# A change to a kernel

A Trainium2 kernel in raw Bass. Each change is traced through the code before it is run; then its result is given, and at the end why.

## The inputs

The reference program's inputs, by name, type and shape:

~~~text
x: float32 [8, 112, 512]
ctx_2048: float32 [8, 375, 512]
mask_BxS2_ik0: int32 [8, 375]
L0_xattn_ln1_w: float32 [512]
L0_xattn_ln1_b: float32 [512]
L0_xattn_ln2_w: float32 [512]
L0_xattn_ln2_b: float32 [512]
L0_xattn_maa_x: float32 [512]
L0_xattn_maa_w1: float32 [512, 160]
L0_xattn_maa_w2: float32 [5, 32, 512]
L0_xattn_maa_stack: float32 [5, 512]
L0_xattn_time_decay: float32 [512]
L0_xattn_decay_w1: float32 [512, 64]
L0_xattn_decay_w2: float32 [64, 512]
L0_xattn_faaaa: float32 [32, 16]
L0_xattn_Wr: float32 [512, 512]
L0_xattn_Wk: float32 [512, 512]
L0_xattn_Wv: float32 [512, 512]
L0_xattn_Wg: float32 [512, 512]
L0_xattn_Wo: float32 [512, 512]
L0_xattn_gn_w: float32 [512]
L0_xattn_gn_b: float32 [512]
L0_xattn_ffn_maa_k: float32 [512]
L0_xattn_ffn_maa_r: float32 [512]
L0_xattn_ffn_Wk: float32 [512, 512]
L0_xattn_ffn_Wr: float32 [512, 512]
L0_xattn_ffn_Wv: float32 [512, 512]
L1_xattn_ln1_scale: float32 [512]
L1_xattn_ln1_offset: float32 [512]
L1_xattn_wq1: float32 [512, 2048]
L1_xattn_bq1: float32 [2048]
L1_xattn_wk1: float32 [512, 2048]
L1_xattn_bk1: float32 [2048]
L1_xattn_wv1: float32 [512, 2048]
L1_xattn_bv1: float32 [2048]
L1_xattn_wo1: float32 [2048, 512]
L1_xattn_bo1: float32 [512]
L1_xattn_bias_k1: float32 [1, 1, 16, 128]
L1_xattn_bias_v1: float32 [1, 1, 16, 128]
L1_xattn_ln2_scale: float32 [512]
L1_xattn_ln2_offset: float32 [512]
L1_xattn_wq2: float32 [512, 2048]
L1_xattn_bq2: float32 [2048]
L1_xattn_wk2: float32 [512, 2048]
L1_xattn_bk2: float32 [2048]
L1_xattn_wv2: float32 [512, 2048]
L1_xattn_bv2: float32 [2048]
L1_xattn_wo2: float32 [2048, 512]
L1_xattn_bo2: float32 [512]
L1_xattn_bias_k2: float32 [1, 1, 16, 128]
L1_xattn_bias_v2: float32 [1, 1, 16, 128]
L1_xattn_ln_mlp_scale: float32 [512]
L1_xattn_ln_mlp_offset: float32 [512]
L1_xattn_w_fc1: float32 [512, 2048]
L1_xattn_b_fc1: float32 [2048]
L1_xattn_w_fc2: float32 [2048, 512]
L1_xattn_b_fc2: float32 [512]
L2_xattn_q_w: float32 [512, 512]
L2_xattn_q_b: float32 [512]
L2_xattn_kv_w: float32 [512, 1024]
L2_xattn_kv_b: float32 [1024]
L2_xattn_out_w: float32 [512, 512]
L2_xattn_out_b: float32 [512]
L2_xattn_postnorm_w: float32 [512]
L2_xattn_mlp_w1: float32 [512, 2048]
L2_xattn_mlp_b1: float32 [2048]
L2_xattn_mlp_w2: float32 [2048, 512]
L2_xattn_mlp_b2: float32 [512]
L3_xattn_w_q: float32 [512, 512]
L3_xattn_w_k: float32 [512, 512]
L3_xattn_w_v: float32 [512, 512]
L3_xattn_w_o: float32 [512, 512]
L3_xattn_alpha: float32 []
~~~

## The kernel

This version passes the check below. Parts that the changes do not touch are left out, as marked.

~~~python
from contextlib import ExitStack
import numpy as np
import concourse.bass as bass
from concourse import mybir
F32 = mybir.dt.float32
F32R = mybir.dt.float32r
I32 = mybir.dt.int32
ACT = mybir.ActivationFunctionType
ALU = mybir.AluOpType
AX = mybir.AxisListType
P = 128
B, T, D = 8, 112, 512
S = 375
SP = S + 1
C = D // P
NT = B * T
HALF = NT // 2
HB = B // 2
H0, S0 = 32, 16
HK, G = 4, 4
# ... lines 21 to 25 left out
SCALE1 = 128.0 ** -0.5
# ... lines 27 to 51 left out
def build(nc, x_in, ctx_in, ctxT_in, prev_in, s0_in, mask_in, w_in, vec_in, rows_in, bv_in,
# ... lines 53 to 57 left out
    class Engine:
        def __init__(self, eng, name):
            self.eng, self.sem, self.count, self.seen = eng, sem(name), 0, {}
        def wait(self, *tokens):
            for token in tokens:
                if token is None:
                    continue
                if isinstance(token, list):
                    self.wait(*token)
                    continue
                s, n = token
                if self.seen.get(s.name, 0) < n:
                    self.eng.wait_ge(s, n)
                    self.seen[s.name] = n
        def done(self, instruction):
            self.count += 1
            instruction.then_inc(self.sem, 1)
            return (self.sem, self.count)
        def last(self):
            return (self.sem, self.count) if self.count else None
    pe = Engine(nc.tensor, "pe_done")
# ... lines 79 to 85 left out
        def start(self, dst, src, *after):
            sp.wait((self.sem, self.count) if self.count else None, *after)
            sp.eng.dma_start(dst, src).then_inc(self.sem, 16)
            self.count += 16
            return (self.sem, self.count)
# ... lines 91 to 103 left out
    X = sb("residual", [T, B, D])
    Hh = sb("act_hi", [P, C, NT], F32R)
    Hl = sb("act_lo", [P, C, NT], F32R)
# ... lines 107 to 109 left out
    mv = sb("mean_var", [T, HB, 2])
    rstd = sb("rstd", [T, HB, 2])
    minus_half = sb("minus_half", [T, HB])
    Z = sb("normalised", [T, D])
    row = sb("bias_row", [T, D])
    bank = [stack.enter_context(nc.psum_tensor(f"bank{i}", [P, 512], F32)) for i in range(8)]
    def V(name, i, n=P):
        return vec[0:n, VEC_AT[name][0] + i:VEC_AT[name][0] + i + 1]
    class Ring:
        def __init__(self, banks):
            self.banks, self.free, self.at = banks, {b: None for b in banks}, 0
        def take(self):
            i = self.banks[self.at % len(self.banks)]
            self.at += 1
            pe.wait(self.free[i])
            return i
# ... lines 126 to 146 left out
    def feed_weights():
        n = w_state["split"]
        if n == len(ORDER) or n >= NSLOT and (n - NSLOT) not in w_free:
            return
        slot, free = n % NSLOT, w_free.get(n - NSLOT)
        act.wait(w_state["loaded"], free)
        his, los = [], []
        for c in range(0, C, 2):
            his.append(act.done(nc.scalar.copy(Wh[:, slot, c:c + 2, :], Wraw[:, c:c + 2, :])))
        pool.wait(w_state["loaded"], free)
        for i, c in enumerate(range(0, C, 2)):
            pool.wait(his[i])
            los.append(pool.done(nc.gpsimd.tensor_tensor(
                Wl[:, slot, c:c + 2, :], Wraw[:, c:c + 2, :], Wh[:, slot, c:c + 2, :].bitcast(F32),
                ALU.subtract)))
        w_ready[n] = his + los
        w_state["raw_free"] = his + los
        w_state["split"] += 1
        stage_next_weight()
    w_state["use"] = 0
    class Weight:
# ... lines 168 to 172 left out
        def need(self):
            while w_state["split"] <= self.n:
                feed_weights()
            pe.wait(w_ready[self.n])
        def block(self, c, a, n):
            return Wh[:, self.slot, c, a:a + n], Wl[:, self.slot, c, a:a + n]
        def give_up(self):
            w_free[self.n] = [pe.last()]
    def mm3(dst, left, right, first, last):
        nc.tensor.matmul(dst, left[0], right[0], start=first, stop=False)
        nc.tensor.matmul(dst, left[0], right[1], start=False, stop=False)
        return nc.tensor.matmul(dst, left[1], right[0], start=False, stop=last)
    def split_psum(src, hi, lo, ready, free=(), bias=None):
        act.wait(ready, *free)
        if bias is None:
            t_hi = act.done(nc.scalar.copy(hi, src))
        else:
            t_hi = act.done(nc.scalar.activation(hi, src, ACT.Identity, bias=bias))
        dve.wait(ready, t_hi, *free)
        if bias is None:
            t_lo = dve.done(nc.vector.tensor_tensor(lo, src, hi.bitcast(F32), ALU.subtract))
        else:
            t_lo = dve.done(nc.vector.scalar_tensor_tensor(
                out=lo, in0=src, scalar=bias, in1=hi.bitcast(F32), op0=ALU.add, op1=ALU.subtract))
        return [t_hi, t_lo]
    def split_sbuf(src, hi, lo, ready, free=()):
        act.wait(ready, *free)
        t_hi = act.done(nc.scalar.copy(hi, src))
        pool.wait(ready, t_hi, *free)
        t_lo = pool.done(nc.gpsimd.tensor_tensor(lo, src, hi.bitcast(F32), ALU.subtract))
        return [t_hi, t_lo]
    def inverse_root(n, src, eps, ready):
        dve.wait(ready)
        t = dve.done(nc.vector.tensor_scalar(rstd[:, 0:n, 1], src, eps, None, ALU.add))
        pool.wait(t)
        return pool.done(nc.gpsimd.tensor_tensor(rstd[:, 0:n, 0], rstd[:, 0:n, 1], minus_half[:, 0:n], ALU.pow))
    def moments(srcs, ready):
        for k, src in enumerate(srcs):
            dve.wait(ready[k])
            t = dve.done(nc.vector.bn_stats(stats[:, k, :], src))
        for k, src in enumerate(srcs):
            dve.wait(t)
            t = dve.done(nc.vector.bn_aggr(mv[:, k, :], stats[:, k, :]))
        return inverse_root(len(srcs), mv[:, 0:len(srcs), 1], 1e-5, t)
    def turn(ring, z, ready):
        i = ring.take()
        pe.wait(ready)
        for c in range(C):
            m = nc.tensor.transpose(bank[i][:, c * T:(c + 1) * T], z[:, c * P:(c + 1) * P], ident[0:T, 0:T])
        return i, pe.done(m)
    z_read = [None]
    def normalised_turn(ring, src, k, t_root):
        dve.wait(t_root, z_read[0])
# ... lines 226 to 237 stand in the diff
                ts.append(act.done(nc.scalar.activation(at, at, ACT.Identity, scale=V(scale, c), bias=V(offset, c))))
            cols = slice(b * T, (b + 1) * T)
# ... lines 240 to 248 stand in the diff
    phase.append(ExitStack())
    stack.enter_context(phase[-1])
    ring = Ring([0, 1, 2, 3, 4, 5])
    y_banks = [6, 7]
    xn = sb("xn", [P, C, HB, T + 1])
    sx = sb("sx", [P, C, HB, T])
    tmp = sb("tmp", [P, 2, HB, T + 1])
    mx = sb("mx", [P, 2, HB, T])
    x5 = sb("x5", [P, 2, HB, T])
# ... lines 258 to 267 left out
    s0 = sb("s0", [P, C, S0, B])
# ... lines 269 to 277 left out
    AB = [ab2[:, 0], ab2[:, 1], tmp[:, 0], tmp[:, 1]]
    YB = [yb2[:, 0], yb2[:, 1], x5[:, 0], x5[:, 1]]
    NB = 4
    c0 = sem("const0")
    n = 0
    for dst, src in ((prev[:], prev_in), (maa_w1[:], maa_w1_in), (maa_w2[:], maa_w2_in[0:P]),
                     (maa_w24[:], maa_w2_in[P:P + 32]), (dec_w1[:], dec_w1_in), (dec_w2[:], dec_w2_in),
                     (heads[:], heads_in), (place[:], place_in), (pick_in[:], pick_in_dram), (s0[:], s0_in)):
        nc.sync.dma_start(dst, src).then_inc(c0, 16)
        n += 16
    consts0 = (c0, n)
# ... lines 289 to 293 left out
    Xs = [([Hh[:, c, k * HALF:(k + 1) * HALF] for c in range(C)], [Hl[:, c, k * HALF:(k + 1) * HALF] for c in range(C)])
# ... lines 295 to 298 left out
    scratch = {"tmp": [None, None], "x5": [None, None], "mx": [None, None]}
    t_prep = {}
    def prepare(half):
        b0 = half * HB
        t_xn, t_sx = [], []
        got = t_prep[half] = {"xn": t_xn, "sx": t_sx}
        def first():
            got["root"] = moments([X[:, b0 + k, :] for k in range(HB)], [constants] * HB)
        def norm(k):
            i, t, _ = normalised_turn(ring, X[:, b0 + k, :], k, got["root"])
            act.wait(t, last_mix)
            ts = [act.done(nc.scalar.activation(xn[:, c, k, 1:T + 1], bank[i][:, c * T:(c + 1) * T], ACT.Identity,
                                                scale=V("ln1_w", c), bias=V("ln1_b", c))) for c in range(C)]
            ring.free[i] = ts
            t_xn.extend(ts)
        def shift():
            act.wait(consts0, last_mix)
            t_xn.append(act.done(nc.scalar.copy(xn[:, :, :, 0], prev[:, 1, :, b0:b0 + HB])))
            pool.wait(t_xn, last_mix)
            for c in range(C):
                t_sx.append(pool.done(nc.gpsimd.tensor_tensor(sx[:, c], xn[:, c, :, 0:T], xn[:, c, :, 1:T + 1],
                                                              ALU.subtract)))
        def low_rank():
            i1, i2 = ring.take(), ring.take()
            pe.wait(consts0)
            for c in range(C):
                dve.wait(t_xn, t_sx[c], scratch["mx"][c % 2])
                t = dve.done(nc.vector.scalar_tensor_tensor(out=mx[:, c % 2], in0=sx[:, c], scalar=V("maa_x", c),
                                                            in1=xn[:, c, :, 1:T + 1], op0=ALU.mult, op1=ALU.add))
                pe.wait(t)
                nc.tensor.matmul(bank[i1][:, 0:HALF], maa_w1[:, c, 0:P], flat(mx[:, c % 2]), start=c == 0, stop=c == C - 1)
                scratch["mx"][c % 2] = pe.done(nc.tensor.matmul(
                    bank[i2][0:32, 0:HALF], maa_w1[:, c, P:160], flat(mx[:, c % 2]), start=c == 0, stop=c == C - 1))
            act.wait(scratch["mx"][1], last_mix)
            got["th"] = [act.done(nc.scalar.activation(th[:], bank[i1][:, 0:HALF], ACT.Tanh)),
                         act.done(nc.scalar.activation(th4[:], bank[i2][0:32, 0:HALF], ACT.Tanh))]
            ring.free[i1] = ring.free[i2] = got["th"]
        return [first, lambda: norm(0), lambda: norm(1), lambda: norm(2), lambda: norm(3), shift, low_rank]
    def mixed(half, j, k):
        got = t_prep[half]
        out_t = []
        pe.wait(got["th"])
        for c in range(C):
            i = ring.take()
            if j < 4:
                left, right = maa_w2[32 * j:32 * j + 32, c * P:(c + 1) * P], th[32 * j:32 * j + 32, :]
            else:
                left, right = maa_w24[:, c * P:(c + 1) * P], th4[:]
            t = pe.done(nc.tensor.matmul(bank[i][:, 0:HALF], left, right, start=True, stop=True))
            s = c % 2
            dve.wait(t, scratch["tmp"][s], got["sx"])
            t = dve.done(nc.vector.scalar_tensor_tensor(
# ... lines 351 to 358 stand in the diff
            out_t.append(ts)
        return out_t
    def project_block(weight, o, k, t_in):
        i = ring.take()
        for c in range(C):
            pe.wait(t_in[c])
            m = mm3(bank[i][:, 0:HALF], weight.block(c, o * P, P), (Xs[k][0][c], Xs[k][1][c]), c == 0, c == C - 1)
        xs_read[k] = t = pe.done(m)
        return i, t
    first_steps = prepare(0)
    first_steps[0]()
    feed_weights()
    for f in first_steps[1:]:
        f()
    dve.wait(consts0)
# ... lines 374 to 380 stand in the diff
        b0 = half * HB
        t_in1 = mixed(half, 1, 0)
        feed_weights()
        t_in0 = mixed(half, 0, 1)
        i = ring.take()
        for c in range(C):
            pe.wait(t_in1[c])
            nc.tensor.matmul(bank[i][0:64, 0:HALF], dec_w1[:, c, :], Xs[0][0][c].bitcast(F32), start=c == 0, stop=False)
# ... lines 389 to 391 left out
        ring.free[i] = t_thd = act.done(nc.scalar.activation(thd[:], bank[i][0:64, 0:HALF], ACT.Tanh))
        t_in3 = mixed(half, 3, 0)
        feed_weights()
        pe.wait(t_thd)
        t_w = []
        for c in range(C):
            i = ring.take()
# ... lines 399 to 401 left out
            ring.free[i] = t = act.done(nc.scalar.activation(
                inner, by_batch(bank[i][:, 0:HALF]), ACT.Exp, bias=V("time_decay", c)))
            act.wait(t)
            t_w.append(act.done(nc.scalar.activation(inner, inner, ACT.Exp, scale=-1.0)))
        t_k, t_r, t_v = [], [], []
        wk = Weight("k")
        wk.need()
        for o in range(C):
            i, t = project_block(wk, o, 1, t_in0)
            act.wait(t)
            ring.free[i] = t = act.done(nc.scalar.copy(flat(kT[:, o]), bank[i][:, 0:HALF]))
            t_k.append(t)
        wk.give_up()
        feed_weights()
# ... lines 416 to 418 left out
        for o in range(C):
            i, t = project_block(wr, o, 0, t_in3)
            act.wait(t)
            ring.free[i] = t = act.done(nc.scalar.copy(flat(rT[:, o]), bank[i][:, 0:HALF]))
            t_r.append(t)
        wr.give_up()
        feed_weights()
        wv = Weight("v")
        wv.need()
        for o in range(C):
# ... lines 429 to 431 left out
            t_v.append(ts)
        wv.give_up()
        feed_weights()
        t_in4 = mixed(half, 4, 1)
        last_mix = [pool.last(), pe.last(), dve.last()]
        t_att = []
        for o in range(C):
            s = o % 2
            dve.wait(t_k[o], t_r[o], t_v[o], scratch["tmp"][s], scratch["x5"][s], att_read)
# ... lines 441 to 444 left out
            scratch["tmp"][s] = t = pe.done(nc.tensor.matmul(bank[i][:, 0:HALF], heads[:], tmp[:, s, :, 0:T], start=True, stop=True))
            dve.wait(t)
            t1 = dve.done(nc.vector.tensor_tensor(flat(att[:, o]), bank[i][:, 0:HALF], vh[o].bitcast(F32), ALU.mult))
            ring.free[i] = t2 = dve.done(nc.vector.tensor_tensor(flat(x5[:, s]), bank[i][:, 0:HALF], vl[o].bitcast(F32), ALU.mult))
            dve.wait(t1, t2)
            t_att.append(dve.done(nc.vector.tensor_tensor(flat(att[:, o]), flat(att[:, o]), flat(x5[:, s]), ALU.add)))
            scratch["x5"][s] = t_att[-1]
        ab_free[2:4], yb_free[2:4] = scratch["tmp"], scratch["x5"]
# ... lines 453 to 456 left out
        steps = [(o, d) for o in range(C) for d in range(S0)]
        picked = {}
        var_read = [None, None]
        def spread(n):
            if n < len(steps):
                o, d = steps[n]
                i = pick_ring.take()
                pe.wait(t_v[o], t_pick_made)
                nc.tensor.matmul(bank[i][:, 0:HALF], pick[:, d, :], vh[o], start=True, stop=False)
                picked[n] = i, pe.done(nc.tensor.matmul(bank[i][:, 0:HALF], pick[:, d, :], vl[o], start=False, stop=True))
        def sum_rows(n, t):
            o, d = steps[n]
# ... lines 469 to 472 left out
            yb_free[n % NB] = t = pe.done(nc.tensor.matmul(
                bank[j][:, 0:HALF], place[:, S0 - 1 - d:S0 - 1 - d + P], flat(YB[n % NB]),
                start=d == 0, stop=d == S0 - 1))
            if d == S0 - 1:
                dve.wait(t, t_att[o])
                ring.free[j] = t_att[o] = dve.done(nc.vector.tensor_tensor(
                    flat(att[:, o]), bank[j][:, 0:HALF], flat(att[:, o]), ALU.add))
# ... lines 480 to 484 left out
        def centre(o):
            i = ring.take()
# ... lines 487 to 489 left out
            ring.free[i] = t_c[o] = dve.done(nc.vector.scalar_tensor_tensor(
                out=flat(att[:, o]), in0=bank[i][:, 0:HALF], scalar=-1.0 / S0, in1=flat(att[:, o]),
                op0=ALU.mult, op1=ALU.add))
        def variance(o):
            s = o % 2
            pool.wait(t_c[o], scratch["mx"][s])
            t = pool.done(nc.gpsimd.tensor_tensor(flat(mx[:, s]), flat(att[:, o]), flat(att[:, o]), ALU.mult))
            i = ring.take()
            pe.wait(t)
            scratch["mx"][s] = t = pe.done(nc.tensor.matmul(bank[i][:, 0:HALF], heads[:], flat(mx[:, s]), start=True, stop=True))
            dve.wait(t, t_y_of[o])
            ring.free[i] = t_c[o] = dve.done(nc.vector.tensor_scalar(flat(rT[:, o]), bank[i][:, 0:HALF], 1.0 / S0, 1e-5,
                                                                     ALU.mult, ALU.add))
        prep = prepare(1) if half == 0 else []
        ahead, lag = 3, 2
# ... lines 505 to 522 stand in the diff
            sums.append((n, t))
            if len(sums) > lag:
                sum_rows(*sums.pop(0))
            if o > 0 and d == 4:
                gate(o - 1)
            if o > 0 and d == 7:
                centre(o - 1)
            if o > 0 and d == 10:
                variance(o - 1)
            if prep and d in (2, 12):
                prep.pop(0)()
            if n in (20, 40):
                feed_weights()
        for x in sums:
            sum_rows(*x)
        ring.banks = [0, 1, 2, 3, 4, 5]
        gate(C - 1)
        wg.give_up()
        centre(C - 1)
        variance(C - 1)
        scratch["tmp"], scratch["x5"] = ab_free[2:4], yb_free[2:4]
# ... lines 544 to 546 left out
        t_root = []
        for o in range(C):
            act.wait(t_c[o])
            t_root.append(act.done(nc.scalar.activation(flat(rT[:, o]), flat(rT[:, o]), ACT.Sqrt)))
        for o in range(C):
            dve.wait(t_root[o])
            t = dve.done(nc.vector.reciprocal(flat(rT[:, o]), flat(rT[:, o])))
            dve.wait(t)
            t = dve.done(nc.vector.scalar_tensor_tensor(out=flat(att[:, o]), in0=flat(att[:, o]), scalar=V("gn_w", o),
                                                        in1=flat(rT[:, o]), op0=ALU.mult, op1=ALU.mult))
            dve.wait(t, t_g[o])
            t = dve.done(nc.vector.scalar_tensor_tensor(out=flat(att[:, o]), in0=flat(att[:, o]), scalar=V("gn_b", o),
                                                        in1=flat(kT[:, o]), op0=ALU.add, op1=ALU.mult))
            t_gn.append(split_sbuf(flat(att[:, o]), Xs[0][0][o], Xs[0][1][o], t, [pe.last()]))
        att_read = t_gn
        wo = Weight("o")
        wo.need()
        for i4 in range(HB):
            i = ring.take()
            for c in range(C):
                pe.wait(t_gn[c])
                m = mm3(bank[i][0:T, :], (Xs[0][0][c][:, i4 * T:(i4 + 1) * T], Xs[0][1][c][:, i4 * T:(i4 + 1) * T]),
                        wo.block(c, 0, D), c == 0, c == C - 1)
            xs_read[0] = t = pe.done(m)
            dve.wait(t)
            ring.free[i] = dve.done(nc.vector.tensor_tensor(X[:, b0 + i4, :], bank[i][0:T, :], X[:, b0 + i4, :], ALU.add))
        wo.give_up()
        feed_weights()
    new_phase()
    ring = Ring(list(range(8)))
    xn = sb("xn1", [P, C, B, T + 1])
# ... lines 578 to 586 left out
    t_row = load_row("bo1")
    t_xn, t_sx = {}, {}
    act.wait(t_prev)
    t_p = act.done(nc.scalar.copy(xn[:, :, :, 0], prev[:, 0, :, :]))
    xm_free = [None, None]
    n_xm = 0
    def ffn_norm(half):
        bs = range(half * HB, half * HB + HB)
        t_root = moments([X[:, b, :] for b in bs], [None] * HB)
        ts = [t_p]
        for k, b in enumerate(bs):
            i, t, _ = normalised_turn(ring, X[:, b, :], k, t_root)
            act.wait(t)
            for c in range(C):
                ring.free[i] = t = act.done(nc.scalar.activation(
                    xn[:, c, b, 1:T + 1], bank[i][:, c * T:(c + 1) * T], ACT.Identity, scale=V("ln2_w", c),
                    bias=V("ln2_b", c)))
# ... lines 604 to 610 left out
    def ffn_mix(name, half, hi, lo):
        nonlocal n_xm
        ts = []
        for c in range(C):
            s = n_xm % 2
            n_xm += 1
            bs = slice(half * HB, half * HB + HB)
            dve.wait(t_sx[half, c], t_xn[half], xm_free[s])
            t = dve.done(nc.vector.scalar_tensor_tensor(out=xm[:, s], in0=sx[:, c, bs], scalar=V(name, c),
                                                        in1=xn[:, c, bs, 1:T + 1], op0=ALU.mult, op1=ALU.add))
            cols = slice(half * HALF, (half + 1) * HALF)
            xm_free[s] = split_sbuf(flat(xm[:, s]), hi[:, c, cols], lo[:, c, cols], t)
            ts.append(xm_free[s])
# ... lines 624 to 630 left out
    def receptance(half, t_in):
        wr.need()
        for b in range(half * HB, half * HB + HB):
            i = ring.take()
            for c in range(C):
                pe.wait(t_in[c])
                m = mm3(bank[i][0:T, :], (kh[:, c, b * T:(b + 1) * T], kl[:, c, b * T:(b + 1) * T]), wr.block(c, 0, D),
# ... lines 638 to 641 left out
        return pe.last()
    def ffn_keys(half, kh_free):
        nonlocal n_xm
        wk.need()
        cols = slice(half * HALF, (half + 1) * HALF)
        for o in range(C):
            i = ring.take()
            for c in range(C):
                pe.wait(t_km[half][c])
                m = mm3(bank[i][:, 0:HALF], wk.block(c, o * P, P), (Hh[:, c, cols], Hl[:, c, cols]), c == 0, c == C - 1)
# ... lines 652 to 657 left out
            t = dve.done(nc.vector.tensor_tensor(flat(xm[:, s]), flat(xm[:, s]), flat(xm[:, s]), ALU.mult))
            t_kk[half, o] = xm_free[s] = split_sbuf(flat(xm[:, s]), kh[:, o, cols], kl[:, o, cols], t, [kh_free])
    ffn_norm(0)
    t_r0 = ffn_mix("ffn_maa_r", 0, kh, kl)
    t_km[0] = ffn_mix("ffn_maa_k", 0, Hh, Hl)
# ... lines 663 to 665 left out
    t_km[1] = ffn_mix("ffn_maa_k", 1, Hh, Hl)
    feed_weights()
    ffn_keys(0, r0_read)
    r1_read = receptance(1, t_r1)
    wr.give_up()
    ffn_keys(1, r1_read)
    wk.give_up()
    wv.need()
    ft = [None, None]
# ... lines 675 to 680 stand in the diff
            pe.wait(t_kk[b // HB, c])
            m = mm3(bank[i][0:T, :], (kh[:, c, b * T:(b + 1) * T], kl[:, c, b * T:(b + 1) * T]), wv.block(c, 0, D),
                    c == 0, c == C - 1)
        t = pe.done(m)
        dve.wait(t, t_rr[b], ft[b % 2])
# ... lines 686 to 697 stand in the diff
    cxl = sb("ctx_lo", [P, 2, C, SP], F32R)
    qg = sb("q_group", [P, HK, NT])
    qh = sb("q_hi", [P, HK, T], F32R)
    ql = sb("q_lo", [P, HK, T], F32R)
    Kh = sb("K_hi", [P, HK, SP], F32R)
    Kl = sb("K_lo", [P, HK, SP], F32R)
    Vt = sb("V", [P, 3, D])
    Pm = sb("probs", [T, HK, SP])
    PT = sb("probs_T", [P, HK, 3, T])
    oh = sb("o_hi", [P, HK, T], F32R)
    ol = sb("o_lo", [P, HK, T], F32R)
    bv = sb("v_bias", [P, 2, D])
    mxs = sb("max", [T, HK])
    nb = sb("minus_max", [T, HK])
    ssum = sb("sum", [T, HK])
    rsum = sb("inv_sum", [T, HK])
    ctx_stream = Stream("ctx_loaded")
    bv_stream = Stream("bv_loaded")
    units = [(layer, g, b) for layer in (1, 2) for g in range(G) for b in range(B)]
# ... lines 717 to 723 left out
    def split_ctx(n):
        if n < len(units):
            s = n % 2
            ts = []
            for c in range(0, C, 2):
                ts += split_sbuf(ctx_raw[:, c:c + 2, :], cxh[:, s, c:c + 2, :], cxl[:, s, c:c + 2, :],
                                 ctx_loaded[0], [cx_free[s]])
            cx_ready[s] = ctx_raw_free[0] = ts
# ... lines 732 to 739 stand in the diff
        t_pt = []
        def transposes(h):
            i = work.take()
            pe.wait(t_p[h])
            for j, (k0, kn) in enumerate(KTILES):
                m = nc.tensor.transpose(bank[i][0:kn, j * T:(j + 1) * T], Pm[:, h, k0:k0 + kn], ident[0:T, 0:T])
            t = pe.done(m)
            e, f = (act, nc.scalar.copy) if h % 2 else (dve, nc.vector.tensor_copy)
            e.wait(t, free["PT"])
            work.free[i] = t2 = e.done(f(PT[:, h].rearrange("p j t -> p (j t)"), bank[i][:, 0:3 * T]))
            t_pt.append(t2)
            if h == HK - 1:
                free["P"] = t
        def values():
            i = work.take()
            pe.wait(t_pt, t_vs)
            for h in range(HK):
                for j, (k0, kn) in enumerate(KTILES):
# ... lines 758 to 760 left out
            free["V"] = free["PT"] = t
            ts = split_psum(bank[i][:, 0:HK * T], oh[:].rearrange("p h t -> p (h t)"),
                            ol[:].rearrange("p h t -> p (h t)"), t, [free["o"]])
            work.free[i] = ts
            u["t_o"] = ts
        def outputs():
            i = work.take()
            wo_block.need()
            pe.wait(u["t_o"])
            for h in range(HK):
                m = mm3(bank[i][0:T, :], (oh[:, h, :], ol[:, h, :]), wo_block.block(h, 0, D), h == 0, h == HK - 1)
            free["o"] = t = pe.done(m)
            dve.wait(t, t_x[b])
# ... lines 774 to 786 stand in the diff
            wk = Weight(f"k{layer}_{g}")
            wv = Weight(f"v{layer}_{g}")
# ... lines 789 to 819 stand in the diff
            for b in range(B):
# ... lines 821 to 829 stand in the diff
                pe.wait(cxr)
                t_ks = []
                for h in range(HK):
                    i = work.take()
                    for c in range(C):
                        m = mm3(bank[i][:, 0:SP], wk.block(c, h * P, P), (cxh[:, s, c, :], cxl[:, s, c, :]),
                                c == 0, c == C - 1)
                    t = pe.done(m)
                    ts = split_psum(bank[i][:, 0:S], Kh[:, h, 0:S], Kl[:, h, 0:S], t, [free["K"]],
                                    bias=V(f"bk{layer}", g * HK + h))
                    work.free[i] = ts
                    t_ks.append(ts)
                    if h >= 1 and steps:
# ... lines 843 to 850 stand in the diff
                    for c in range(C):
                        m = mm3(bank[i][0:kn, :], (cxh[:, s, c, k0:k0 + kn], cxl[:, s, c, k0:k0 + kn]),
                                wv.block(c, 0, D), c == 0, c == C - 1)
                    t = pe.done(m)
                    if steps and j == 0:
                        steps.pop(0)()
                    dve.wait(t, t_bv, free["V"])
                    work.free[i] = t = dve.done(nc.vector.tensor_tensor(Vt[0:kn, j, :], bank[i][0:kn, :],
                                                                        bv[0:kn, j // 2, :], ALU.add))
                    u["t_v"].append(t)
                    if steps and j >= 1:
                        steps.pop(0)()
                cx_free[s] = pe.last()
                free["bv"] = dve.last()
# ... lines 865 to 871 stand in the diff
                                    True, True))
                    dve.wait(t)
# ... lines 874 to 897 stand in the diff
    def mlp(tag, bias, func, t_h, t_x):
        Gf = sb(f"g_{tag}", [P, 2, HALF])
        Gh = sb(f"g_hi_{tag}", [P, C, NT], F32R)
        Gl = sb(f"g_lo_{tag}", [P, C, NT], F32R)
        gf_free = [None, None]
        gh_free = [None, None]
        n = 0
        for g in range(4):
            w1 = Weight(f"m{tag}a_{g}")
            w2 = Weight(f"m{tag}b_{g}")
            w1.need()
            t_g = {}
            for half in range(2):
                cols = slice(half * HALF, (half + 1) * HALF)
                pe.wait(t_h[half * HB:half * HB + HB])
                for o in range(C):
                    i = ring.take()
                    for c in range(C):
                        m = mm3(bank[i][:, 0:HALF], w1.block(c, o * P, P), (Hh[:, c, cols], Hl[:, c, cols]),
# ... lines 917 to 921 left out
                    ring.free[i] = t = act.done(nc.scalar.activation(Gf[:, s], bank[i][:, 0:HALF], func,
                                                                     bias=V(bias, g * C + o)))
                    t_g[half, o] = gf_free[s] = split_sbuf(Gf[:, s], Gh[:, o, cols], Gl[:, o, cols], t, [gh_free[half]])
                if half == 0:
                    feed_weights()
            w1.give_up()
            w2.need()
            for b in range(B):
                i = ring.take()
                for o in range(C):
                    pe.wait(t_g[b // HB, o])
                    m = mm3(bank[i][0:T, :], (Gh[:, o, b * T:(b + 1) * T], Gl[:, o, b * T:(b + 1) * T]),
                            w2.block(o, 0, D), o == 0, o == C - 1)
                t = pe.done(m)
                gh_free[b // HB] = t
                dve.wait(t, t_x[b])
                ring.free[i] = t_x[b] = dve.done(nc.vector.tensor_tensor(X[:, b, :], bank[i][0:T, :], X[:, b, :], ALU.add))
                if b == HB:
                    feed_weights()
            w2.give_up()
        return t_x
    new_phase()
    ring = Ring(list(range(8)))
    t_h = [normed[b][0] for b in range(B)]
    mlp("1", "b_fc1", ACT.Gelu, t_h, [normed[b][1] for b in range(B)])
    new_phase()
    ring = Ring([0, 1, 2, 3])
    ctx_raw = sb("ctx_raw2", [P, C, SP])
    q2 = sb("q2", [P, C, NT])
    qh = sb("q2_hi", [P, C, T], F32R)
    ql = sb("q2_lo", [P, C, T], F32R)
# ... lines 953 to 963 left out
    mxs = sb("max2", [T, H2])
    nb = sb("minus_max2", [T, H2])
    ssum = sb("sum2", [T, 2, H2])
    rsum = sb("inv_sum2", [T, H2])
# ... lines 968 to 976 left out
    for b in range(B):
        i, t = turn(ring, X[:, b, :], None)
        cols = slice(b * T, (b + 1) * T)
        ts = split_psum(bank[i][:, 0:C * T].rearrange("p (c t) -> p c t", c=C), Hh[:, :, cols], Hl[:, :, cols], t)
        ring.free[i] = ts
        t_h.append(ts)
    def project2(weight, half, bias, dst, free):
        cols = slice(half * HALF, (half + 1) * HALF)
        pe.wait(t_h[half * HB:half * HB + HB])
        ts = []
# ... lines 987 to 995 left out
    wq = Weight("p_q")
    wq.need()
    t_q = []
    for half in range(2):
# ... lines 1000 to 1002 left out
    wk, wv, wo = Weight("p_k"), Weight("p_v"), Weight("p_o")
# ... lines 1004 to 1025 left out
    def keys(b, o):
# ... lines 1027 to 1031 left out
        ring.free[i] = t_ks[o] = split_psum(bank[i][:, 0:SP], Kh[:, o, 0:SP], Kl[:, o, 0:SP], t, [key_read[o]],
                                            bias=V("k2_b", o))
# ... lines 1034 to 1039 left out
    def values(b, j):
        nonlocal cx_free
        k0, kn = KTILES2[j]
        cols = slice(b * T, (b + 1) * T)
# ... lines 1044 to 1051 left out
        ring.free[i] = t_vs[b % 2, j] = e.done(f(Vt[0:kn, b % 2, j, :], bank[i][0:kn, :]))
    def queries(b):
        nonlocal t_qs, t_mask, t_mask_in
        t_qs = split_sbuf(q2[:, :, b * T:(b + 1) * T], qh[:], ql[:], t_q, key_read)
        dve.wait(t_mask_in, logits_read)
        t_mask = dve.done(nc.vector.tensor_scalar(mask[:, 0:SP], mask_i[:], 0.0, GAP, ALU.is_equal, ALU.mult))
        if b + 1 < B:
            t_mask_in = mask_stream.start(mask_i[:], mask_in[b + 1], t_mask)
    t_e = [None] * 4
    def logits(b, o):
        pe.wait(t_qs, t_ks[o], t_klat_split)
        t_m = []
# ... lines 1064 to 1074 left out
        dve.wait(t_m)
        t = dve.done(nc.vector.tensor_scalar(nb[:, 4 * o:4 * o + 4], mxs[:, 4 * o:4 * o + 4], -SCALE2, None, ALU.mult))
        act.wait(t)
        for k in range(4):
            h = 4 * o + k
            t_e[k] = act.done(nc.scalar.activation(Pm[:, k, :], Pm[:, k, :], ACT.Exp, bias=nb[:, h:h + 1],
                                                   scale=SCALE2, accum_out=ssum[:, b % 2, h:h + 1]))
    o_bank = {}
    def block(b, o):
        nonlocal n_head
        later = []
        def transposes(k):
            nonlocal n_head
            s = n_head % NPT
            n_head += 1
            i = ring.take()
            pe.wait(t_e[k])
            for j, (k0, kn) in enumerate(KTILES2):
                m = nc.tensor.transpose(bank[i][0:kn, j * T:(j + 1) * T], Pm[:, k, k0:k0 + kn], ident[0:T, 0:T])
            prob_read[k] = t = pe.done(m)
            act.wait(t, pt_read[s])
            ring.free[i] = t = act.done(nc.scalar.copy(PT[:, s].rearrange("p j t -> p (j t)"), bank[i][:, 0:4 * T]))
            later.append((k, s, t))
        def product():
            k, s, t = later.pop(0)
            h = 4 * o + k
            pe.wait(t, [t_vs[b % 2, j] for j in range(4)])
            for j, (k0, kn) in enumerate(KTILES2):
                m = nc.tensor.matmul(bank[o_bank[b]][0:T, h * D2:(h + 1) * D2], PT[0:kn, s, j, :],
                                     Vt[0:kn, b % 2, j, h * D2:(h + 1) * D2], start=j == 0, stop=j == 3)
            pt_read[s] = value_read[b % 2] = pe.done(m)
        if o == 0:
            o_bank[b] = ring.take()
            ring.banks = [i for i in ring.banks if i != o_bank[b]]
        transposes(0)
        transposes(1)
        for k in range(2, 4):
            transposes(k)
            product()
        product()
        product()
    def divide(b):
        i = o_bank[b]
        dve.wait(act.last(), value_read[b % 2], a_read)
# ... lines 1119 to 1123 left out
        ring.free[i] = t
        ring.banks = ring.banks + [i]
        return t
    late = {}
    def turn_attended(b):
        cols = slice(b * T, (b + 1) * T)
        i, t = turn(ring, A[:], late["A"])
        act.wait(t, value_proj[b])
        ts = [act.done(nc.scalar.activation(Hh[:, c, cols], bank[i][:, c * T:(c + 1) * T], ACT.Identity,
                                            bias=V("v2_b", c))) for c in range(C)]
        dve.wait(ts)
        ts = ts + [dve.done(nc.vector.scalar_tensor_tensor(
            out=Hl[:, c, cols], in0=bank[i][:, c * T:(c + 1) * T], scalar=V("v2_b", c),
            in1=Hh[:, c, cols].bitcast(F32), op0=ALU.add, op1=ALU.subtract)) for c in range(C)]
        ring.free[i] = ts
        late["AT"], late["A_turned"] = ts, t
    def project_out(b):
        nonlocal a_read
        cols = slice(b * T, (b + 1) * T)
# ... lines 1143 to 1149 left out
        ring.free[i] = t = dve.done(nc.vector.tensor_tensor(A[:], bank[i][0:T, :], o_row[:], ALU.add))
# ... lines 1151 to 1162 left out
    def turn_normed(b):
        nonlocal a_read
        cols = slice(b * T, (b + 1) * T)
        i, t = turn(ring, A[:], late["A"])
        a_read = t
        ts = []
        act.wait(t)
        for c in range(C):
            ts.append(act.done(nc.scalar.activation(q2[:, c, cols], bank[i][:, c * T:(c + 1) * T], ACT.Copy,
                                                    scale=V("post_w", c))))
        ring.free[i] = ts
# ... lines 1174 to 1231 left out
    ring = Ring(list(range(8)))
    t_row = load_row("mlp_b2")
    dve.wait(t_row)
    t_x = [dve.done(nc.vector.tensor_tensor(X[:, b, :], X[:, b, :], row[:], ALU.add)) for b in range(B)]
    mlp("2", "mlp_b1", ACT.Gelu_apprx_tanh, t_h2, t_x)
    new_phase()
    ring = Ring(list(range(8)))
# ... lines 1239 to 1247 left out
    mxs = sb("max3", [T, B])
    nb = sb("minus_max3", [T, B])
    ssum = sb("sum3", [T, B])
    rsum = sb("inv_sum3", [T, B])
# ... lines 1252 to 1265 left out
    for b in range(B):
        i, t = turn(ring, X[:, b, :], None)
        cols = slice(b * T, (b + 1) * T)
        ts = split_psum(bank[i][:, 0:C * T].rearrange("p (c t) -> p c t", c=C), Hh[:, :, cols], Hl[:, :, cols], t)
        ring.free[i] = ts
        t_h.append(ts)
    def project3(w, src, dst, ready, free=()):
        w.need()
        out_t = []
        for half in range(2):
            cols = slice(half * HALF, (half + 1) * HALF)
            pe.wait(ready[half])
# ... lines 1278 to 1290 left out
    wq, wk, wv, wo = (Weight(name) for name in ("e_q", "e_k", "e_v", "e_o"))
    t_q = project3(wq, Hs, Qs, [t_h[0:HB], t_h[HB:B]])
    wq_read = pe.last()
    t_qk = project3(wk, Qs, Rs, t_q)
    h_free = pe.last()
# ... lines 1296 to 1308 left out
    def scores(b):
        s, cols = b % 2, slice(b * T, (b + 1) * T)
# ... lines 1311 to 1321 left out
        ring.free[i] = t_exp[b] = t = act.done(nc.scalar.activation(
            Pm[:, s, 0:S], bank[i][0:T, 0:S], ACT.Exp, bias=nb[:, b:b + 1], scale=SCALE3, accum_out=ssum[:, b:b + 1]))
# ... lines 1324 to 1334 left out
        ring.free[i] = t_pt = dve.done(nc.vector.tensor_copy(PT[:, s].rearrange("p j t -> p (j t)"), bank[i][:, 0:3 * T]))
# ... lines 1336 to 1347 left out
        ring.free[i] = t_a[b] = dve.done(nc.vector.tensor_scalar(A[:, s, :], bank[i][0:T, :], rsum[:, b:b + 1], None, ALU.mult))
    def gathered_turn(b):
        s, cols = b % 2, slice(b * T, (b + 1) * T)
        i, a_read[s] = turn(ring, A[:, s, :], t_a[b])
        ring.free[i] = t_pc[b] = split_psum(bank[i][:, 0:C * T].rearrange("p (c t) -> p c t", c=C), Hh[:, :, cols],
                                            Hl[:, :, cols], a_read[s], [h_free])
# ... lines 1354 to 1380 left out
        ring.free[i] = t = dve.done(nc.vector.scalar_tensor_tensor(
            out=O[s][:], in0=bank[i][0:T, :], scalar=V("alpha", 0, T), in1=X[:, b, :], op0=ALU.mult, op1=ALU.add))
# ... lines 1383 to 1392 left out
def kernel(**inputs):
# ... lines 1394 to 1405 left out
    s0 = ctx[:, 2:2 + S0].reshape(B, C, 8, S0, S0).transpose(2, 3, 1, 4, 0).reshape(P, C, S0, B)
# ... lines 1407 to 1415 left out
        for layer in (1, 2):
# ... lines 1417 to 1438 left out
    for layer in (1, 2):
# ... lines 1440 to 1456 left out
    for name, a in arrays.items():
        a = np.ascontiguousarray(a)
        feeds[f"in_{name}"] = a
        args.append(nc.dram_tensor(f"in_{name}", a.shape, mybir.dt.from_np(a.dtype), kind="ExternalInput").ap())
    args.append(nc.dram_tensor("out_y", (B, T, D), F32, kind="ExternalOutput").ap())
# ... lines 1462 to 1464 left out
~~~

## The check

Each version is built for the chip and then run in the instruction-level simulator with its race detector on. The run must end, and the outputs must be finite and agree with the reference within bounds. A version can fail by a data race, a semaphore race, a deadlock, NaN or inf, wrong values, a read of memory that it has not written, or a refusal by the build. The simulator fills memory that was never written with NaN and refuses most reads of bytes that still belong to an earlier tile.

## Change 1, to the kernel above

~~~diff
--- before.py
+++ after.py
@@ -226,12 +226,19 @@
         t = dve.done(nc.vector.tensor_scalar(Z[:], src, mv[:, k, 0:1], rstd[:, k, 0:1], ALU.subtract, ALU.mult))
         i, z_read[0] = turn(ring, Z[:], t)
         return i, z_read[0], t
-    def norm_split(ring, bs, scale, offset, ready, h_free, t_row):
-        t_root = moments([X[:, b, :] for b in bs], ready)
-        out_t = {}
-        for k, b in enumerate(bs):
-            i, t_turn, t_z = normalised_turn(ring, X[:, b, :], k, t_root)
-            act.wait(t_turn)
+    def norm_steps(ring, b, scale, offset, ready, h_free, t_row, out):
+        got = {}
+        def start():
+            t = moments([X[:, b, :]], [ready()])
+            dve.wait(t, z_read[0])
+            got["z"] = dve.done(nc.vector.tensor_scalar(Z[:], X[:, b, :], mv[:, 0, 0:1], rstd[:, 0, 0:1],
+                                                        ALU.subtract, ALU.mult))
+            dve.wait(t_row, got["z"])
+            got["x"] = dve.done(nc.vector.tensor_tensor(X[:, b, :], X[:, b, :], row[:], ALU.add))
+        def finish():
+            i, t = turn(ring, Z[:], got["z"])
+            z_read[0] = t
+            act.wait(t)
             ts = []
             for c in range(C):
                 at = bank[i][:, c * T:(c + 1) * T]
@@ -240,9 +247,8 @@
             ts = split_psum(bank[i][:, 0:C * T].rearrange("p (c t) -> p c t", c=C), Hh[:, :, cols], Hl[:, :, cols],
                             ts, [h_free])
             ring.free[i] = ts
-            dve.wait(t_row, t_z)
-            out_t[b] = ts, dve.done(nc.vector.tensor_tensor(X[:, b, :], X[:, b, :], row[:], ALU.add))
-        return out_t
+            out[b] = ts, got["x"]
+        return [start, finish]
     row_stream = Stream("row_loaded")
     def load_row(name, *after):
         return row_stream.start(row[:], rows_in[ROWS.index(name)], *after)
@@ -351,8 +357,8 @@
                 out=tmp[:, s, :, 0:T], in0=by_batch(bank[i][:, 0:HALF]), scalar=V(f"maa_{j}", c),
                 in1=sx[:, c], op0=ALU.add, op1=ALU.mult))
             ring.free[i] = t
-            pool.wait(t, scratch["x5"][s], got["xn"])
-            t = pool.done(nc.gpsimd.tensor_tensor(x5[:, s], tmp[:, s, :, 0:T], xn[:, c, :, 1:T + 1], ALU.add))
+            dve.wait(t, scratch["x5"][s], got["xn"])
+            t = dve.done(nc.vector.tensor_tensor(x5[:, s], tmp[:, s, :, 0:T], xn[:, c, :, 1:T + 1], ALU.add))
             scratch["tmp"][s] = t
             ts = split_sbuf(flat(x5[:, s]), Xs[k][0][c], Xs[k][1][c], t, [xs_read[k]])
             scratch["x5"][s] = ts
@@ -374,7 +380,7 @@
     t_pick_made = [dve.done(nc.vector.tensor_scalar(pick[:, d, :], heads[:], pick_in[:, d:d + 1], None, ALU.mult))
                    for d in range(S0)]
     t_w0 = dve.done(nc.vector.memset(wT[:, :, :, 0:1], 0.0))
-    pool.wait(consts0)
+    act.wait(consts0)
     ab_free, yb_free = [None] * NB, [None] * NB
     att_read = None
     for half in range(2):
@@ -505,18 +511,25 @@
         pick_ring = Ring([0, 1, 2, 3])
         pick_ring.free = ring.free
         ring.banks = [4, 5]
+        t_init = {}
+        def initial(n):
+            if n < len(steps):
+                o, d = steps[n]
+                act.wait(ab_free[n % NB])
+                t_init[n] = act.done(nc.scalar.copy(AB[n % NB][:, :, 0], s0[:, o, d, b0:b0 + HB]))
         for n in range(ahead):
             spread(n)
+            if n < 2:
+                initial(n)
         for n, (o, d) in enumerate(steps):
             s = n % NB
             spread(n + ahead)
             i, t = picked.pop(n)
-            pool.wait(ab_free[s])
-            t_init = pool.done(nc.gpsimd.tensor_copy(AB[s][:, :, 0], s0[:, o, d, b0:b0 + HB]))
+            initial(n + 2)
             dve.wait(t, ab_free[s], t_k[o])
             ring.free[i] = t_kv_of[o] = t = dve.done(nc.vector.tensor_tensor(
                 AB[s][:, :, 1:T + 1], by_batch(bank[i][:, 0:HALF]), kT[:, o], ALU.mult))
-            dve.wait(t, t_init, t_w[o])
+            dve.wait(t, t_init.pop(n), t_w[o])
             t = dve.done(nc.vector.tensor_tensor_scan(flat(AB[s]), flat(wT[:, o]), flat(AB[s]), 0.0, ALU.mult, ALU.add))
             pool.wait(t, yb_free[s], t_r[o])
             ab_free[s] = t_y_of[o] = t = pool.done(nc.gpsimd.tensor_tensor(YB[s], AB[s][:, :, 0:T], rT[:, o], ALU.mult))
@@ -675,6 +688,7 @@
     t_x = [None] * B
     h_read = pe.last()
     normed = {}
+    lag_steps = []
     for b in range(B):
         i = ring.take()
         for c in range(C):
@@ -686,12 +700,15 @@
         ring.free[i] = t = dve.done(nc.vector.tensor_tensor(f_tmp[:, b % 2, :], bank[i][0:T, :], rr[:, b, :], ALU.mult))
         pool.wait(t)
         t_x[b] = ft[b % 2] = pool.done(nc.gpsimd.tensor_tensor(X[:, b, :], f_tmp[:, b % 2, :], X[:, b, :], ALU.add))
-        if b >= 2:
-            normed |= norm_split(ring, [b - 2], "a1_s", "a1_o", [t_x[b - 2]], h_read, t_row)
+        if b >= 1:
+            lag_steps += norm_steps(ring, b - 1, "a1_s", "a1_o", lambda b=b: t_x[b - 1], h_read, t_row, normed)
+        for _ in range(1 if b == 1 else 2):
+            if lag_steps:
+                lag_steps.pop(0)()
         if b % 3 == 0:
             feed_weights()
     wv.give_up()
-    normed |= norm_split(ring, [B - 2, B - 1], "a1_s", "a1_o", t_x[B - 2:B], h_read, t_row)
+    lag_steps.pop(0)()
     new_phase()
     ctx_raw = sb("ctx_raw", [P, C, SP])
     cxh = sb("ctx_hi", [P, 2, C, SP], F32R)
@@ -732,8 +749,8 @@
             load_ctx(n + 1)
     split_ctx(0)
     work = Ring([0, 1, 2, 3])
+    last_tail = norm_steps(work, B - 1, "a1_s", "a1_o", lambda: t_x[B - 1], h_read, t_row, normed)
     t_logit_free = [None] * HK
-    t_x = [None] * B
     free = {"K": None, "V": None, "P": None, "PT": None, "o": None, "q": None, "bv": None, "qg": None}
     def tail(u):
         t_p, t_vs, wo_block, b = u["t_p"], u["t_v"], u["wo"], u["b"]
@@ -774,13 +791,16 @@
             work.free[i] = t_x[b] = dve.done(nc.vector.tensor_tensor(X[:, b, :], bank[i][0:T, :], X[:, b, :], ALU.add))
             if b == B - 1:
                 wo_block.give_up()
-        def norm():
-            bs = [b - 1] if b < B - 1 else [b - 1, b]
-            normed.update(norm_split(work, bs, *u["norm"], [t_x[k] for k in bs], u["h_read"], u["t_row"]))
-        return [lambda: transposes(0), lambda: transposes(1), lambda: transposes(2), lambda: transposes(3),
-                values, outputs] + ([norm] if u["norm"] and b > 0 else [])
+        steps = [lambda: transposes(0), lambda: transposes(1), lambda: transposes(2), lambda: transposes(3),
+                 values, outputs]
+        if u["norm"] and b > 0:
+            start, finish = norm_steps(work, b - 1, *u["norm"], lambda: t_x[b - 1], h_read[(b - 1) // HB], u["t_row"], normed)
+            steps = [start] + steps[0:2] + [finish] + steps[2:]
+        if u["norm"] and b == B - 1:
+            steps += norm_steps(work, b, *u["norm"], lambda: t_x[b], h_read[b // HB], u["t_row"], normed)
+        return steps
     n_unit = 0
-    last_tail = []
+    h_read = [None, None]
     for layer in (1, 2):
         for g in range(G):
             wq = Weight(f"q{layer}_{g}")
@@ -789,31 +809,25 @@
             wo = Weight(f"o{layer}_{g}")
             t_bv = bv_stream.start(bv[:], bv_in[(layer - 1) * G + g], free["bv"])
             wq.need()
-            t_q = []
-            for half in range(2):
-                if half == 1:
-                    while last_tail:
+            t_q = [[], []]
+            def queries(half, h):
+                cols = slice(half * HALF, (half + 1) * HALF)
+                i = work.take()
+                pe.wait([normed[b][0] for b in range(half * HB, half * HB + HB)])
+                for c in range(C):
+                    m = mm3(bank[i][:, 0:HALF], wq.block(c, h * P, P), (Hh[:, c, cols], Hl[:, c, cols]),
+                            c == 0, c == C - 1)
+                h_read[half] = t = pe.done(m)
+                act.wait(t, free["qg"])
+                work.free[i] = t = act.done(nc.scalar.activation(qg[:, h, cols], bank[i][:, 0:HALF], ACT.Identity,
+                                                                 bias=V(f"bq{layer}", g * HK + h)))
+                t_q[half].append(t)
+            for h in range(HK):
+                queries(0, h)
+                for _ in range((0, 2, 2, 1)[h]):
+                    if last_tail:
                         last_tail.pop(0)()
-                for h in range(HK):
-                    cols = slice(half * HALF, (half + 1) * HALF)
-                    i = work.take()
-                    pe.wait([normed[b][0] for b in range(half * HB, half * HB + HB)])
-                    for c in range(C):
-                        m = mm3(bank[i][:, 0:HALF], wq.block(c, h * P, P), (Hh[:, c, cols], Hl[:, c, cols]),
-                                c == 0, c == C - 1)
-                    t = pe.done(m)
-                    act.wait(t, free["qg"])
-                    work.free[i] = t = act.done(nc.scalar.activation(qg[:, h, cols], bank[i][:, 0:HALF], ACT.Identity,
-                                                                     bias=V(f"bq{layer}", g * HK + h)))
-                    t_q.append(t)
-                    for _ in range(2):
-                        if last_tail:
-                            last_tail.pop(0)()
-            wq.give_up()
-            h_read = pe.last()
-            if g == 0:
-                t_x = [normed[b][1] for b in range(B)]
-                t_row = load_row("bo2" if layer == 1 else "b_fc2", t_x)
+            feed_weights()
             bk0 = VEC_AT[f"bias_k{layer}"][0] + g * HK
             learned = vec[:, bk0:bk0 + HK]
             t_lk = split_sbuf(learned, Kh[:, :, S], Kl[:, :, S], None, [free["K"]])
@@ -821,9 +835,9 @@
                 s = n_unit % 2
                 cxr = cx_ready[s]
                 steps = last_tail
-                u = {"b": b, "wo": wo, "t_v": [], "t_p": [], "h_read": h_read, "t_row": t_row,
+                u = {"b": b, "wo": wo, "t_v": [], "t_p": [], "t_row": t_row,
                      "norm": None if g < G - 1 else ("a2_s", "a2_o") if layer == 1 else ("am_s", "am_o")}
-                t_qs = split_sbuf(qg[:, :, b * T:(b + 1) * T], qh[:], ql[:], t_q, [free["q"]])
+                t_qs = split_sbuf(qg[:, :, b * T:(b + 1) * T], qh[:], ql[:], t_q[b // HB], [free["q"]])
                 if b == B - 1:
                     free["qg"] = t_qs
                 wk.need()
@@ -843,8 +857,14 @@
                         steps.pop(0)()
                         if h >= 3:
                             steps.pop(0)()
+                    if h == 0:
+                        split_ctx(n_unit + 1)
                 if b == B - 1:
                     wk.give_up()
+                if b < HB:
+                    queries(1, b)
+                if b == HB - 1:
+                    wq.give_up()
                 wv.need()
                 for j, (k0, kn) in enumerate(KTILES):
                     i = work.take()
@@ -865,7 +885,7 @@
                 if b == B - 1:
                     wv.give_up()
                 pe.wait(t_qs, t_lk)
-                t_e, t_m = [], []
+                t_m = []
                 for h in range(HK):
                     pe.wait(t_ks[h], t_logit_free[h])
                     t = pe.done(mm3(bank[4 + h][0:T, 0:SP], (qh[:, h, :], ql[:, h, :]), (Kh[:, h, :], Kl[:, h, :]),
@@ -874,24 +894,25 @@
                     t_m.append(dve.done(nc.vector.tensor_reduce(mxs[:, h:h + 1], bank[4 + h][0:T, 0:SP], AX.X, ALU.max)))
                 free["K"] = free["q"] = pe.last()
                 n_unit += 1
-                split_ctx(n_unit)
-                dve.wait(t_m)
-                t = dve.done(nc.vector.tensor_scalar(nb[:], mxs[:], -SCALE1, None, ALU.mult))
-                act.wait(t, free["P"])
                 for h in range(HK):
+                    dve.wait(t_m[h])
+                    t = dve.done(nc.vector.tensor_scalar(nb[:, h:h + 1], mxs[:, h:h + 1], -SCALE1, None, ALU.mult))
+                    act.wait(t, free["P"])
                     t_logit_free[h] = t = act.done(nc.scalar.activation(
                         Pm[:, h, :], bank[4 + h][0:T, 0:SP], ACT.Exp, bias=nb[:, h:h + 1], scale=SCALE1,
                         accum_out=ssum[:, h:h + 1]))
-                    t_e.append(t)
-                dve.wait(t_e)
-                t = dve.done(nc.vector.reciprocal(rsum[:], ssum[:]))
-                pool.wait(t)
                 for h in range(HK):
+                    dve.wait(t_logit_free[h])
+                    t = dve.done(nc.vector.reciprocal(rsum[:, h:h + 1], ssum[:, h:h + 1]))
+                    pool.wait(t)
                     u["t_p"].append(pool.done(nc.gpsimd.tensor_scalar(Pm[:, h, :], Pm[:, h, :], rsum[:, h:h + 1], 1.0,
                                                                       ALU.mult, ALU.mult)))
                 while steps:
                     steps.pop(0)()
                 last_tail = tail(u)
+                if g == 0 and b == 0:
+                    t_x = [normed[k][1] for k in range(B)]
+                    t_row = load_row("bo2" if layer == 1 else "b_fc2", t_x)
                 feed_weights()
     for f in last_tail:
         f()
~~~

### Trace

1. The hunks in the diff's order.
   - `norm_split` becomes `norm_steps` (start, finish), touching stats/mv/rstd slot 0, `Z`, `X[:, b]`, `Hh`/`Hl` columns and `normed`.
   - `mixed`: the x5 add moves from Pool to DVE.
   - `pool.wait(consts0)` becomes `act.wait(consts0)`.
   - The scan's initial column moves from Pool to ACT, issued two steps ahead, into `AB[..., 0]`.
   - The FFN loop uses a `lag_steps` queue, and the norm of batch 7 becomes `last_tail`.
   - `tail` gets interleaved norm steps; `h_read` becomes a pair.
   - Half-1 queries move into units 0..3; `wq.give_up()` moves to unit 3; `split_ctx` moves to h == 0; nb and rsum become per-head; the `t_x`/`t_row` reload moves to the end of unit 0.

2. `norm_steps`. Slot 0 of stats, mv and rstd is reused every call. DVE waits for the Pool pow token before it writes Z, and Pool's next pow waits for a later DVE token, so `rstd[:, 0, 0]` is not overwritten under a reader. Z is written after `z_read[0]`, which `finish` sets. Could a second start precede the previous finish? Lists are first-in first-out and always hold start before finish, so no.

3. `lag_steps`. b=0 adds none. b=1 adds start0, finish0 and pops start0. b=2 adds two and pops finish0, start1. b=7 adds start6, finish6 and pops finish5, start6. One entry, finish6, remains and is popped after `wv.give_up()`. Counts agree. `lambda b=b: t_x[b - 1]` binds b early, and `t_x = [None] * B` is gone, so `t_x[B - 1]` survives for `last_tail`.

4. x5 add on DVE. `dve.wait(t, scratch["x5"][s], got["xn"])` covers tmp's producer, x5's readers and ACT's xn writes. Later writers of xn and sx wait on `last_mix`, which contains `dve.last()`. All operands are SBUF and start at partition 0. Closed.

5. Initial column. ACT reads s0 after `act.wait(consts0)`. At trip n, `initial(n + 2)` waits on `ab_free[(n+2)%4]`, set at trip n-2 by Pool's YB product, the last reader of that slot. Trips 0 and 1 are covered before the loop; at trip 63, n+2=65 is not below 64. The scan waits on `t_init.pop(n)`. For n=2 the slot is `tmp[:, 0]`, guarded by `scratch["tmp"]`, a PE token. DVE writes columns 1..T while ACT writes column 0, which are disjoint. No cycle, because ACT waits only on older Pool or PE work.

6. Per-head softmax. `nb[:, h]` is written by DVE after `t_m[h]`; the reduce follows a logit matmul that waited on `t_logit_free[h]`, hence on the old ACT reader of nb. The reciprocal waits on ACT's accumulator token. rsum's old Pool reader precedes `free["P"]`, which ACT waited on. Ordered.

7. `split_ctx(n_unit + 1)` at h == 0 runs before `n_unit += 1`, so it addresses the same unit as before, slot (n+1)%2, guarded by `cx_free`. Fine.

8. Weight lifetime. `wq` now stays held until unit 3, while wk, wv and then wo (in unit 0's tail, run during unit 1) are needed. With q at index m, `feed_weights` for m+3 needs m+3-NSLOT given up. Four slots suffice (m-1 is the previous wo, given up by unit 0); three would loop for ever in `need()`. NSLOT is on a left-out line, so this stays undecided.

9. Half-1 queries against `last_tail`. The removed lines `if half == 1: while last_tail: last_tail.pop(0)()` guaranteed every norm had run before half 1 was projected. Does the new code still guarantee it?
   - Layer 1, g=0: `last_tail` holds start7, finish7. The pops per head are (0,2,2,1), so h=1 runs both. `queries(1, 0)` comes later. Good.
   - g=1..3: `last_tail` has six entries and no norm, because `"norm": None if g < G - 1`. Good.

10. Layer 2, g=0. The preceding unit is layer 1, g=3, b=7, with norm set. `tail` builds [start6, T0, T1, finish6, T2, T3, values, outputs], then `steps += norm_steps(work, b, ...)` adds start7, finish7: ten entries. The half-0 loop pops 0+2+2+1 = 5: start6, T0, T1, finish6, T2. Left: T3, values, outputs, start7, finish7.

11. Unit b=0 of that group sets `steps = last_tail`. In the key loop, `if h >= 1 and steps:` pops one, and `if h >= 3:` pops another. h=0 pops none, h=1 T3, h=2 values, h=3 outputs and start7. That is four; finish7 remains. Next comes `if b < HB: queries(1, b)` with b=0, before the value loop whose j=0 would pop finish7.

12. What does `queries(1, 0)` see? It does `pe.wait([normed[b][0] for b in range(half * HB, half * HB + HB)])`. Entries 4, 5 and 6 were replaced by layer 1's g=3 norms. `normed[7]` is set only by `out[b] = ts, got["x"]` in finish, so it still holds the token of the `a1_s` norm, long satisfied. `Hh`/`Hl` columns 784..895 still hold batch 7's layer-1 query input. The matmuls therefore project stale, finite data into `qg[:, 0, 784:896]`, and nothing recomputes that head: units 1..3 call heads 1, 2 and 3 only.

13. Is this a race instead? finish7 is issued afterwards: its transposes follow on PE, and ACT and DVE write Hh/Hl after `act.wait(t)` with a later PE count. The Trainium skill's TensorE page states that matmuls start and complete in program order, so that count implies the query matmuls have finished reading. The stale read is ordered with both writers; the bytes were written and belong to Hh, so no NaN and no foreign-tile read arises.

14. Size of the error. Batch 7, layer 2, group 0, head 0 gets queries from X before layer 1's attention, scaled by a1 rather than a2. The softmax of one head in sixteen changes, then passes through wo into X and all later stages. The hi/lo splitting suggests bounds near fp32, though the bounds are not printed.

15. Forecast. The stale head-0 query is fixed by program order, so it is met on every schedule. The slot count in step 8 is only a possible build loop. Finite wrong values in batch 7 are expected.

Verdict before the run: it gives wrong values (chance of passing: 7 in 100).

### Result

The version failed with a data race.

~~~text
RaceCondition: Single-core race (core 0)
READ(V) without proper synchronization with prior op WRITE(V) which is DVE instruction #1206, but this READ is only synchronized with DVE instructions through #1205.
Prior Instruction I-12654 : DVE TensorTensor wait:S[pe_done]>=903 out=[dt.float32@V_set+512:[[1536, 128], [1, 512]]] in=[dt.float32@bank1_set:[[512, 128], [1, 512]], dt.float32@v_bias_set:[[1024, 128], [1, 512]]] op=AluOpType.add  update:S[dve_done]++1
Current Instruction I-12679 :  PE Matmult out=[dt.float32@bank0_set:[[512, 128], [1, 112]]] in=[dt.float32@probs_T_set+112:[[1344, 128], [1, 112]], dt.float32@V_set+512:[[1536, 128], [1, 128]]] start_tensor_calc=False stop_tensor_calc=False tile_size=(128, 128) tile_position=(0, 0) 
~~~

## Trying a fix

PE read V tile 1 for head 0 (`probs_T+112`, `V+512`), but had waited on DVE only through #1205; #1206 is the add writing that tile. In g == 3, the tail of b = 1..6 has eight entries, `values` seventh, because the change put start and finish before it. The next unit pops four in its key loop and one before the j == 0 add, T3 after j == 1 and `values` after j == 2. It then reads V already overwritten, waiting for the older tokens in `t_vs`. Six entries must be popped before the value loop. Draining to two at h == 3 gives that and leaves six-entry tails unchanged. Steps 10 to 12 show the same slip elsewhere: finish7 must precede `queries(1, 0)`, so unit 0 drains there.

~~~diff
--- before.py
+++ after.py
@@ -856,5 +856,5 @@
                     if h >= 1 and steps:
                         steps.pop(0)()
-                        if h >= 3:
+                        while h >= 3 and len(steps) > 2:
                             steps.pop(0)()
                     if h == 0:
@@ -863,4 +863,6 @@
                     wk.give_up()
                 if b < HB:
+                    while b == 0 and steps:
+                        steps.pop(0)()
                     queries(1, b)
                 if b == HB - 1:
~~~

Eight entries now leave `values` and `outputs` after the keys, so `values` is popped before the first V add. In layer 2's first unit, T3, `values` and `outputs` run in the key loop, then start7 and finish7 before the half-1 query. All new waits name earlier instructions, so no cycle appears, and the steps hold no bank across a pop. The build already finished, which eases the slot doubt; a hidden later race remains the main risk. Chance of passing: 88 in 100.

The patched version passed the check.

The pass confirms that the two hunks together close the reported race and leave wrong values in no output beyond the check's bounds; the patched version was not run on a chip. The patch cures the fault, but neither hunk was tested alone. It gives up some interleaving: at h == 3 finish, T2 and T3 come back to back, and in layer 2's first unit start7 leaves the key loop and finish7 leaves the value loop.

## Why change 1 failed

The rule comes from the code: `values` of the previous unit must be issued before the `Vt` adds of the next unit overwrite what it reads. Only then is the token in `free["V"]`, for which those adds wait, the newest reader's. Before the change the norm came last in the queue, so `values` was always fifth and was popped at j=0 or, across a group boundary, in the half-0 query loop, in both cases before the add.

The second fault, found in steps 10 to 12, has its own rule: `pe.wait` on `normed[7][0]` orders a query only after the norm whose token the entry holds when the wait is built. The finish step must therefore be called before the half-1 query.

A chip would be harmed: PE has waited for the j=0 add, so it multiplies old probabilities by the new unit's V.

The trace in hindsight. Step 11 read the pop loop, but only for layer 2's unit b=0, where queue and prior pops differ; no step counted the eight-entry queue that units b=2 to 7 of g=3 pop. The printed `if steps and j >= 1:` after the `Vt` add, with `steps = [start] + steps[0:2] + [finish] + steps[2:]`, was enough to count it. Step 1 noted the interleaving and no later step asked which fixed pop positions the old six-step order relied on.

Steps 10 to 12 hold on recount. That stale read is a second fault, later in the program and not reached by the failing run. Step 15 erred in making it the first failure. The patched version lacks it, because unit 0 drains its queue before `queries(1, 0)`.

To carry over. When steps are inserted into a queue that a loop pops at fixed places, recount for each queue length where every old step now lands relative to the writes that reuse the buffers it reads. A wait list captured from the earlier unit does not cover those newer writes.
